# Regrouping the routed images into larger expert batches, with a deeper residual ring and a smaller scratch tile for the output-norm squares

A Trainium2 kernel in raw Bass, reviewed for correctness before it was run.

## The reference

~~~python
import numpy as np
import jax
import jax.numpy as jnp
def _softmax(x, axis=-1):
    return jax.nn.softmax(x, axis=axis)
def _gelu(x):
    return jax.nn.gelu(x, approximate=True)
def _silu(x):
    return jax.nn.silu(x)
def _sigmoid(x):
    return jax.nn.sigmoid(x)
def _layernorm(x, axis=-1, eps=1e-05):
    m = jnp.mean(x, axis=axis, keepdims=True)
    v = jnp.var(x, axis=axis, keepdims=True)
    return (x - m) / jnp.sqrt(v + eps)
def _scatter_add(tgt, idx, src, axis=0):
    return tgt.at[idx].add(src)
def _segment_sum(src, seg, n):
    return jax.ops.segment_sum(src, seg, n)
kernel_name = 'mk_metaformer_d1_conv_nchw256_r2_adef15'
def setup_inputs(seed: int=0):
    np.random.seed(seed)
    _w = jnp.asarray
    def _rec_inputs():
        import jax
        import jax.numpy as jnp
        _gk = jax.random.key(seed)
        x = -0.0003929 + 0.9999 * jax.random.normal(jax.random.fold_in(_gk, 1), (16, 128, 32, 32), jnp.float32)
        return x
    x = _rec_inputs()
    def _L0_conv_setup():
        import jax, jax.numpy as jnp
        import numpy as np
        HEADS = 4
        HEAD_DIM = 32
        DIM = 128
        HIDDEN = HEADS * HEAD_DIM
        SCALE = HEAD_DIM ** (-0.5)
        def rmsnorm(x, g):
            inv = jax.lax.rsqrt(jnp.sum(x * x, axis=1, keepdims=True) + 1e-12)
            return x * inv * (g * x.shape[1] ** 0.5)[None, :, None, None]
        key = jax.random.key(seed)
        k1, k2, k3 = jax.random.split(key, 3)
        b, H, W = (16, 32, 32)
        x = jax.random.normal(k1, (b, DIM, H, W), dtype=jnp.float32)
        W_qkv = jax.random.normal(k2, (3 * HIDDEN, DIM), dtype=jnp.float32) * DIM ** (-0.5)
        W_out = jax.random.normal(k3, (DIM, HIDDEN), dtype=jnp.float32) * HIDDEN ** (-0.5)
        b_out = jnp.zeros((DIM,), dtype=jnp.float32)
        g_norm = jnp.ones((DIM,), dtype=jnp.float32)
        g_out = jnp.ones((DIM,), dtype=jnp.float32)
        return {'x': x, 'W_qkv': W_qkv, 'W_out': W_out, 'b_out': b_out, 'g_norm': g_norm, 'g_out': g_out}
    _L0_conv_all = _L0_conv_setup()
    _L0_conv_in = {k: v for k, v in _L0_conv_all.items() if k in ('W_qkv', 'W_out', 'b_out', 'g_norm', 'g_out')}
    del _L0_conv_all
    def _L0_ffn_setup():
        import jax, jax.numpy as jnp
        import numpy as np
        B, T, D, H, E = (16, 2048, 128, 256, 8)
        key = jax.random.key(seed)
        ks = jax.random.split(key, 5)
        x = jax.random.normal(ks[0], (B, T, D), dtype=jnp.float32)
        gate_w = jax.random.normal(ks[1], (D, E), dtype=jnp.float32) * 0.02
        gate_b = jnp.zeros((E,), dtype=jnp.float32)
        W1 = jax.random.normal(ks[2], (E, D, H), dtype=jnp.float32) * 0.02
        b1 = jnp.zeros((E, H), dtype=jnp.float32)
        W2 = jax.random.normal(ks[3], (E, H, D), dtype=jnp.float32) * 0.02
        b2 = jnp.zeros((E, D), dtype=jnp.float32)
        return {'x': x, 'gate_w': gate_w, 'gate_b': gate_b, 'W1': W1, 'b1': b1, 'W2': W2, 'b2': b2}
    _L0_ffn_all = _L0_ffn_setup()
    _L0_ffn_in = {k: v for k, v in _L0_ffn_all.items() if k in ('gate_w', 'gate_b', 'W1', 'b1', 'W2', 'b2')}
    del _L0_ffn_all
    return {'x': x, 'L0_conv_W_qkv': _L0_conv_in['W_qkv'], 'L0_conv_W_out': _L0_conv_in['W_out'], 'L0_conv_b_out': _L0_conv_in['b_out'], 'L0_conv_g_norm': _L0_conv_in['g_norm'], 'L0_conv_g_out': _L0_conv_in['g_out'], 'L0_ffn_gate_w': _L0_ffn_in['gate_w'], 'L0_ffn_gate_b': _L0_ffn_in['gate_b'], 'L0_ffn_W1': _L0_ffn_in['W1'], 'L0_ffn_b1': _L0_ffn_in['b1'], 'L0_ffn_W2': _L0_ffn_in['W2'], 'L0_ffn_b2': _L0_ffn_in['b2']}
def reference(x, L0_conv_W_qkv, L0_conv_W_out, L0_conv_b_out, L0_conv_g_norm, L0_conv_g_out, L0_ffn_gate_w, L0_ffn_gate_b, L0_ffn_W1, L0_ffn_b1, L0_ffn_W2, L0_ffn_b2):
    import jax
    import jax.numpy as jnp
    def _L0_conv_ref(x, W_qkv, W_out, b_out, g_norm, g_out):
        import jax, jax.numpy as jnp
        import numpy as np
        HEADS = 4
        HEAD_DIM = 32
        DIM = 128
        HIDDEN = HEADS * HEAD_DIM
        SCALE = HEAD_DIM ** (-0.5)
        def rmsnorm(x, g):
            inv = jax.lax.rsqrt(jnp.sum(x * x, axis=1, keepdims=True) + 1e-12)
            return x * inv * (g * x.shape[1] ** 0.5)[None, :, None, None]
        b, c, H, W = x.shape
        n = H * W
        xn = rmsnorm(x, g_norm)
        qkv = jnp.einsum('bchw,oc->bohw', xn, W_qkv)
        qkv = qkv.reshape(b, 3, HEADS, HEAD_DIM, n)
        q, k, v = (qkv[:, 0], qkv[:, 1], qkv[:, 2])
        q = jax.nn.softmax(q, axis=-2)
        k = jax.nn.softmax(k, axis=-1)
        context = jnp.einsum('bhdn,bhen->bhde', k, v)
        out = jnp.einsum('bhde,bhdn->bhen', context, q) * SCALE
        out = out.reshape(b, HIDDEN, H, W)
        out = jnp.einsum('bchw,oc->bohw', out, W_out) + b_out[None, :, None, None]
        return rmsnorm(out, g_out)
    def _L0_ffn_ref(x, gate_w, gate_b, W1, b1, W2, b2):
        import jax, jax.numpy as jnp
        import numpy as np
        B, T, D, H, E = (16, 2048, 128, 256, 8)
        Bb, Tt, Dd = x.shape
        Ee = gate_w.shape[1]
        xf = x.reshape(-1, Dd)
        N = xf.shape[0]
        logits = xf @ gate_w + gate_b
        probs = jax.nn.softmax(logits, axis=-1)
        top2_vals, top2_idx = jax.lax.top_k(probs, 2)
        cw = jnp.zeros((N, Ee), dtype=xf.dtype).at[jnp.arange(N)[:, None], top2_idx].add(top2_vals)
        def step(acc, params):
            w1, bb1, w2, bb2, we = params
            h = jax.nn.gelu(xf @ w1 + bb1, approximate=False)
            y = h @ w2 + bb2
            return (acc + we[:, None] * y, None)
        out, _ = jax.lax.scan(step, jnp.zeros_like(xf), (W1, b1, W2, b2, cw.T))
        return out.reshape(Bb, Tt, Dd)
    def _gn(v, G=32, eps=1e-05):
        B_, C_, H_, W_ = v.shape
        g = v.reshape(B_, G, C_ // G, H_, W_)
        m = jnp.mean(g, axis=(2, 3, 4), keepdims=True)
        s = jnp.var(g, axis=(2, 3, 4), keepdims=True)
        return ((g - m) / jnp.sqrt(s + eps)).reshape(v.shape)
    def _ln_c(v, eps=1e-06):
        m = jnp.mean(v, axis=1, keepdims=True)
        s = jnp.var(v, axis=1, keepdims=True)
        return (v - m) / jnp.sqrt(s + eps)
    def _ln_t(v, eps=1e-05):
        m = jnp.mean(v, axis=-1, keepdims=True)
        s = jnp.var(v, axis=-1, keepdims=True)
        return (v - m) / jnp.sqrt(s + eps)
    def _to_tokens(v):
        B_, C_, H_, W_ = v.shape
        return v.reshape(B_, C_, H_ * W_).transpose(0, 2, 1)
    def _from_tokens(t, like):
        B_, C_, H_, W_ = like.shape
        return t.transpose(0, 2, 1).reshape(B_, C_, H_, W_)
    x = x + _L0_conv_ref(_ln_c(x), L0_conv_W_qkv, L0_conv_W_out, L0_conv_b_out, L0_conv_g_norm, L0_conv_g_out)
    t = _to_tokens(x)
    t = t + _L0_ffn_ref(_ln_t(t), L0_ffn_gate_w, L0_ffn_gate_b, L0_ffn_W1, L0_ffn_b1, L0_ffn_W2, L0_ffn_b2)
    x = _from_tokens(t, x)
    return x
_drawn_inputs = setup_inputs
def setup_inputs(seed=0):
    import zlib
    import numpy as np
    out = dict(_drawn_inputs(seed))
    spreads = {'L0_conv_b_out': (0.0, 0.1),
     'L0_conv_g_norm': (1.0, 0.6),
     'L0_conv_g_out': (1.0, 0.2),
     'L0_ffn_gate_b': (0.0, 0.616),
     'L0_ffn_b1': (0.0, 0.8),
     'L0_ffn_b2': (0.0, 0.515)}
    factors = {'L0_ffn_gate_w': 4.05, 'L0_ffn_W1': 8.0, 'L0_ffn_W2': 8.0}
    for name, (base, spread) in spreads.items():
        noise = np.random.default_rng([zlib.crc32(name.encode()), seed]).standard_normal(out[name].shape)
        drawn = base * np.exp(spread * noise) if base else spread * noise
        out[name] = jnp.asarray(drawn.astype(out[name].dtype))
    for name, factor in factors.items():
        out[name] = (out[name] * factor).astype(out[name].dtype)
    return out
~~~

## The kernel before

This version passed the check below.

Parts that the change does not touch are left out, as marked.

~~~python
from contextlib import ExitStack
import concourse.bass as bass
from concourse import mybir
ALU = mybir.AluOpType
ACT = mybir.ActivationFunctionType
X_AXIS = mybir.AxisListType.X
F32 = mybir.dt.float32
BF16 = mybir.dt.bfloat16
I32 = mybir.dt.int32
P = 128
BATCH, CH, TOK = 16, 128, 1024
TILES = TOK // P
HALF = TOK // 2
HT = HALF // P
HEADS, HEAD_DIM = 4, 32
EXPERTS, HIDDEN = 8, 256
KT = HIDDEN // P
LN_C_EPS, LN_T_EPS, RMS_EPS = 1e-6, 1e-5, 1e-12
DENSE = (BATCH - 1,)
ROUTED = tuple(n for n in range(BATCH) if n not in DENSE)
GROUPS = (1, 2, 2, 3, 3, 3, 1)
MAX_GROUP = max(GROUPS)
FIRST = tuple(ROUTED[sum(GROUPS[:g])] for g in range(len(GROUPS)))
CHUNKS = TOK // 256
ROWS = 256
SUB = ROWS // P
BLOCKS = tuple(2 * TOK * size // ROWS + EXPERTS - 1 for size in GROUPS)
BLOCK0 = tuple(sum(BLOCKS[:g]) for g in range(len(GROUPS)))
MAX_BLOCKS, ALL_BLOCKS = max(BLOCKS), sum(BLOCKS)
MOST = MAX_GROUP * TOK // ROWS
CAP = MAX_GROUP * TOK + ROWS
REGION = EXPERTS * CAP + (EXPERTS - 1) * ROWS
WROW = 2 * HIDDEN + KT + CH + 2
B1_COL, B2_COL = 2 * HIDDEN, 2 * HIDDEN + KT
Q_COL, K_COL, V_COL = EXPERTS, EXPERTS + P, EXPERTS + 2 * P
QKV = V_COL + P
WIDE = P + EXPERTS
F_TILES = ((0, 1, 2), (3, 4, 5), (6, 7))
RING = 6
VALUES = 4
IN_BUFS, OUT_BUFS, PLAN_RING = 3, 3, 3
X1_RING, XF_RING, BACK_RING, YG_RING, OUT_RING = 9, 3, 3, 16, 4
X_RING, TOK_RING, QKV_RING, PAIR_RING = 2, 3, 2, 3
BANKS, Y_BUFS = 4, 2
ROOT, SIZE, AHEAD = 10, 11, 0.15
HALF_EXP = 1595932665.0
NEWTON = (0.703952253 * 2.38924456, 0.703952253)
def group_of(n):
    return max(g for g in range(len(GROUPS)) if FIRST[g] <= n)
def group_of_block(q):
    return max(g for g in range(len(GROUPS)) if BLOCK0[g] <= q)
def sent_before(n):
    return sum(m < n for m in ROUTED)
def last_of(p):
    return FIRST[p] + GROUPS[p] - 1
def jobs():
    found = []
    for q in range(ALL_BLOCKS + 1):
        for n in DENSE:
            for e in range(EXPERTS):
                if DENSE_AHEAD[n][e] == q:
                    found += [(1, n, e, c) for c in range(CHUNKS)]
        if q < ALL_BLOCKS:
            found.append((0, q, 0, 0))
    return found
DENSE_AHEAD = {0: (0, 0, 0, 23, 23, 34, 46, 46), BATCH - 1: (ALL_BLOCKS - BLOCKS[-1],) * 4 + (ALL_BLOCKS,) * 4}
JOBS = jobs()
JOB_OF_BLOCK = {job[1]: b for b, job in enumerate(JOBS) if job[0] == 0}
JOB_OF_CHUNK = {job[1:]: b for b, job in enumerate(JOBS) if job[0] == 1}
WLOADS = [b for b, (dense, _, _, c) in enumerate(JOBS) if not dense or c == 0]
WLOAD_OF = [WLOADS.index(JOB_OF_CHUNK[n, e, 0] if dense else b) for b, (dense, n, e, _) in enumerate(JOBS)]
WLAST = [max(b for b in range(len(JOBS)) if WLOAD_OF[b] == w) for w in range(len(WLOADS))]
JOIN_ORDER = sorted(range(BATCH), key=lambda n: (DENSE_AHEAD[n][-1] if n in DENSE else BLOCK0[group_of(n)] + BLOCKS[0] + 4, n))
JOIN_OF = {(n, h): 2 * i + h for i, n in enumerate(JOIN_ORDER) for h in range(2)}
def lay_out():
    steps, last_part = {}, {}
    def parts(engine, name, lengths, after, more=0.12):
        for i, length in enumerate(lengths):
            part = name + (i,)
            step(engine, part, length, [last_part[name]] if i else after, more)
            last_part[name] = part
    def step(engine, name, length, after, more=0.0, bank=None, done=None, table=None):
        steps[name] = engine, length, more, [a[0] if isinstance(a[0], tuple) else a for a in after], bank, done, table
    def of(name, *index):
        return (name,) + index
    def attention(n):
        a = lambda name, m=n: (name, m)
# ... lines 88 to 126 left out
        for h, size in enumerate((0.71, 0.71, 0.48)):
            step("PE", a(f"F{h}"), size, [a("mix"), a("q_ch1")] + ([a(f"F{h - 1}")] if h else chain("norm0") + (
                [("out", n - X1_RING, 1)] if n >= X1_RING else [])), 0.2, f"F{h}", [a(f"norm{h}")])
            before = [a(f"square{h - 1}")] if h else chain("root_s")
            step("ACT", a(f"square{h}"), 0.25 * len(F_TILES[h]), [a(f"F{h}")] + before, 0.25, table="any")
            before = [a(f"norm{h - 1}")] if h else [a("root_s")] + old("logits", 2)
            step("DVE", a(f"norm{h}"), 0.26 * len(F_TILES[h]) + 0.12, before, 0.1)
# ... lines 134 to 143 left out
        for h in range(2):
            before = [a("xf0")] if h else [a("pair_r")] + chain("xf1")
            if n >= XF_RING and not h:
                m = n - XF_RING
                before += [("D1", m)] if m in DENSE else [("send", m, TILES - 1)]
            step("DVE", a(f"xf{h}"), 1.02, before, 0.1)
        parts("DVE", a("choose"), (0.28, 0.22, 0.22, 0.14, 0.14, 0.14, 0.28 if n in DENSE else 0.14) + ((0.14,) if n in DENSE else ()), [a("exp"), a("first")] + ([("add", n - X1_RING, 1)] if n - X1_RING in ROUTED else []) + (
            [("count", ROUTED[sent_before(n) - 1])] if n in ROUTED and sent_before(n) else []) + (
            [("take", JOB_OF_CHUNK[DENSE[DENSE.index(n) - 1], EXPERTS - 1, CHUNKS - 1])] if n in DENSE[1:] else []))
# ... lines 153 to 163 left out
        if n == last_of(p):
            parts("DVE", of("table", p), (0.18, 0.2, 0.2, 0.18, 0.14, 0.25, 0.45, 0.35, 0.12, 0.09, 0.09, 0.33, 0.33, 0.12), [a("place")] + ([("zero", p - PLAN_RING), ("turn", BLOCK0[p - PLAN_RING + 1] - 1)] if p >= PLAN_RING else [])
                 + ([("add", last_of(p - BACK_RING), 1)] if p >= BACK_RING else []))
            step("SP", of("zero", p), 6.0, [("table", p)] + ([("turn", BLOCK0[p - IN_BUFS + 1] - 1)] if p >= IN_BUFS else []), 2.5)
        for t in range(TILES):
            before = [("send", n, t - 1)] if t else ([("send", ROUTED[sent_before(n) - 1], TILES - 1)] if sent_before(n) else [])
            step("POOL", of("send", n, t), 2.49, [a("place"), a("xf1")] + before + ([("turn", BLOCK0[p - IN_BUFS + 1] - 1)] if p >= IN_BUFS else []), 3.0)
        for t in range(TILES):
            m = sent_before(n)
            h = t // HT
            before = [("add", ROUTED[m - YG_RING // TILES], h)] if 2 * m + h >= YG_RING // HT else []
            before += [("fetch", n, t - 1)] if t else ([("fetch", ROUTED[m - 1], TILES - 1)] if m else [])
            before += [("store", q) for q in range(BLOCK0[p], BLOCK0[p] + BLOCKS[p])][-RING:]
# ... lines 177 to 182 left out
    def join(n):
        for h in range(2):
            i = JOIN_OF[n, h]
            before = [("Y", JOIN_ORDER[(i - 1) // 2], (i - 1) % 2)] if i else []
            before += [("store_out", JOIN_ORDER[(i - OUT_RING) // 2], (i - OUT_RING) % 2)] if i >= OUT_RING else []
            ready = ("take", JOB_OF_CHUNK[n, EXPERTS - 1, 2 * h + 1]) if n in DENSE else ("add", n, h)
            step("PE", of("Y", n, h), 1.8 if n in DENSE else 0.45, before + [ready] + ([("cw_t1", n)] if n in DENSE else []), 0.2, f"Y{h}", [("out", n, h)])
            step("ACT", of("out", n, h), 0.48, [("Y", n, h)] + ([("store_out", JOIN_ORDER[(i - OUT_RING) // 2], (i - OUT_RING) % 2)] if i >= OUT_RING else [])
                 + ([("out", JOIN_ORDER[(i - 1) // 2], (i - 1) % 2)] if i else []), 0.15, table="any")
            step("SP", of("store_out", n, h), 0.45, [("out", n, h)], 3.5)
# ... lines 193 to 242 left out
    for (_, w) in [k for k in steps if k[0] == "wload"][:1]:
        e, length, more, after, bank, done, table = steps["wload", w]
        steps["wload", w] = e, length, more, after + [("b1", 0)], bank, done, table
    e, length, more, after, bank, done, table = steps["load", 0]
    steps["load", 0] = e, length, more, after + [("spare", 0)], bank, done, table
    for name, (engine, length, more, after, bank, done, table) in steps.items():
        steps[name] = engine, length, more, [last_part.get(a, a) for a in after], bank, [last_part.get(a, a) for a in done or ()], table
    return arrange(steps)
def arrange(steps):
# ... lines 252 to 283 left out
    while len(start) < len(steps):
        moved = False
        for e in engines:
# ... lines 287 to 293 left out
            if ready_at[name] > now:
# ... lines 295 to 297 left out
                name = max(short, key=lambda x: (urgency[x], str(x)))
            _, length, more, _, bank, done, kind = steps[name]
            if kind in ("exp", "gelu") and kind != table:
                length, table = length + 1.3, kind
            if bank is not None:
                b = min(open_banks, key=lambda b: holds.get(b, -1.0))
                bank_of[bank_key(name)] = b
# ... lines 305 to 328 left out
START, BANK_OF, ENGINE_OF, END = lay_out()
# ... lines 330 to 339 left out
def build(nc, x, w_qkv, w_out, b_out, g_norm, g_out, gate_w, gate_b, w1, b1, w2, b2, out):
    x_dram = x.rearrange("b c h w -> (b c) (h w)")
    out_dram = out.rearrange("b c h w -> (b c) (h w)")
    rows_in = [nc.dram_tensor(f"rows_in{i}", [REGION, CH], F32, kind="Internal").ap() for i in range(IN_BUFS)]
    rows_out = [nc.dram_tensor(f"rows_out{i}", [MAX_BLOCKS * ROWS, CH], F32, kind="Internal").ap() for i in range(OUT_BUFS)]
    experts = nc.dram_tensor("experts", [EXPERTS * P, WROW], F32, kind="Internal").ap()
    with ExitStack() as ctx:
        def sb(name, shape, dt=F32):
            return ctx.enter_context(nc.sbuf_tensor(name, shape, dt))
        def sem(name):
            return ctx.enter_context(nc.semaphore(name))
        ab = ctx.enter_context(nc.psum_tensor("ab", [P, BANKS, HALF], F32))
        h_ps = ctx.enter_context(nc.psum_tensor("h_ps", [P, 2, HALF], F32))
        y_ps = ctx.enter_context(nc.psum_tensor("y_ps", [P, Y_BUFS, HALF], F32))
# ... lines 354 to 356 left out
        before_bf = sb("before_bf", [P, P], BF16)
        zeros = sb("zeros", [P, ROWS * CH // P])
        head_mask = sb("head_mask", [P, P])
        rank = sb("rank", [P, EXPERTS])
        region_i = sb("region_i", [P, EXPERTS], I32)
        region = sb("region", [P, EXPERTS])
        full_i = sb("full_i", [P, MOST], I32)
        full = sb("full", [P, MOST])
        upto_i = sb("upto_i", [P, EXPERTS, EXPERTS], I32)
        upto = sb("upto", [P, EXPERTS, EXPERTS])
        block_i = sb("block_i", [P, MAX_BLOCKS], I32)
        block_no = sb("block_no", [P, MAX_BLOCKS])
        block_row = sb("block_row", [P, MAX_BLOCKS])
        g_norm_bc = sb("g_norm_bc", [P, P])
        g_out_bc = sb("g_out_bc", [P, P])
        b_out_bc = sb("b_out_bc", [P, WIDE])
        gate_b_bc = sb("gate_b_bc", [P, EXPERTS])
        gate_w_sb = sb("gate_w_sb", [P, EXPERTS])
        gate_c = sb("gate_c", [P, EXPERTS])
        gate_g = sb("gate_g", [P, EXPERTS])
        g_out_col = sb("g_out_col", [P, 1])
        b_out_col = sb("b_out_col", [P, 1])
        b_out_rows = sb("b_out_rows", [P, P])
        w_mean = sb("w_mean", [P, 3])
        wqkv_raw = sb("wqkv_raw", [P, 3, P])
        wqkv_c = sb("wqkv_c", [P, 3, P])
        w_out_raw = sb("w_out_raw", [P, P])
        b1_raw = sb("b1_raw", [EXPERTS * KT, P])
        b1_t = sb("b1_t", [P, EXPERTS * KT])
        wqkv_t = sb("wqkv_t", [P, QKV])
        w_out_t = sb("w_out_t", [P, WIDE])
        x_sb = sb("x_sb", [P, X_RING, TOK])
        x_tok = sb("x_tok", [P, TOK_RING, TILES, CH])
        bn1 = sb("bn1", [P, TILES, 6])
        st1 = sb("st1", [P, 4, TILES])
        spread = sb("spread", [P, PAIR_RING, 2, TILES])
        root = sb("root", [P, PAIR_RING, 2, TILES])
        root_y = sb("root_y", [P, 2, TILES])
        root_t = sb("root_t", [P, 2, 2, TILES])
        inverse = sb("inverse", [P, TILES])
        qkv = sb("qkv", [P, QKV_RING, TILES, QKV + 2])
        gate_x = sb("gate_x", [P, 2, TILES, EXPERTS])
        q_stat = sb("q_stat", [P, 3, TILES * HEADS])
        k_part = sb("k_part", [P, P])
        k_max = sb("k_max", [P, 1])
        k_diag = sb("k_diag", [P, P])
        k_recip = sb("k_recip", [P, 1])
        ctx_d = sb("ctx_d", [P, P])
        ctx_t = sb("ctx_t", [P, P])
        mix = sb("mix", [P, 2, WIDE])
        q_ch = sb("q_ch", [P, 2, TOK])
        square = sb("square", [P, TILES, CH])
        gate_f = sb("gate_f", [P, 2, TILES, EXPERTS])
        ss = sb("ss", [P, TILES])
        power = sb("power", [P, TILES])
        size_y = sb("size_y", [P, TILES])
        size_t = sb("size_t", [P, 2, TILES])
        size_r = sb("size_r", [P, TILES])
        x1_tok = sb("x1_tok", [P, X1_RING, TILES, CH])
        bn2 = sb("bn2", [P, TILES, 6])
        st2 = sb("st2", [P, 5, TILES])
        mean2 = sb("mean2", [P, 2, TILES])
        xf_tok = sb("xf_tok", [P, XF_RING, TILES, CH])
        gate = sb("gate", [P, 6, TILES, EXPERTS])
        gate_stat = sb("gate_stat", [P, 6, TILES])
        pick = sb("pick", [P, MAX_GROUP + 1, 2, TILES, EXPERTS])
        picked = sb("picked", [P, TILES + 1, EXPERTS], BF16)
        place = sb("place", [P, TILES, EXPERTS])
        placed = sb("placed", [P, 2, TILES, EXPERTS])
        start_row = sb("start_row", [P, 2, EXPERTS])
        share = sb("share", [P, X1_RING, 2, TILES])
        row_of = sb("row_of", [P, X1_RING, 2, TILES], I32)
        row_back = sb("row_back", [P, BACK_RING, MAX_GROUP, 2, TILES], I32)
        row_f = sb("row_f", [P, MAX_GROUP, 2, TILES])
        tab = sb("tab", [P, 6, EXPERTS])
        tab_m = sb("tab_m", [P, EXPERTS, MOST])
        tab_e = sb("tab_e", [P, EXPERTS, EXPERTS])
        tab_b = sb("tab_b", [P, 2, MAX_BLOCKS, EXPERTS])
        tab_s = sb("tab_s", [P, 2, MAX_BLOCKS])
        moved = sb("moved", [P, MAX_GROUP, 2, TILES, EXPERTS])
        moved_by = sb("moved_by", [P, MAX_GROUP, 2, TILES])
        plan = sb("plan", [P, PLAN_RING, 2 * MAX_BLOCKS + EXPERTS], I32)
        xb = sb("xb", [P, RING, SUB, CH])
        wb = sb("wb", [P, RING, WROW])
        xt = sb("xt", [P, 2, ROWS])
        hid = sb("hid", [P, 2, KT, ROWS])
        yb = sb("yb", [P, RING, SUB, CH])
        y_rows = sb("y_rows", [P, YG_RING, 2, CH])
        out_sb = sb("out_sb", [P, OUT_RING, HALF])
        x_ch = sb("x_ch", [P, TOK])
        cw = sb("cw", [P, 2, TILES, EXPERTS])
        cw_t = sb("cw_t", [EXPERTS, TOK])
        b2_sb = sb("b2_sb", [EXPERTS, CH])
        s_load_qkv, s_load_small, s_experts = sem("load_qkv"), sem("load_small"), sem("experts_in_dram")
        s_spare = sem("spare_rows_zeroed")
        s_const, s_ident, s_before = sem("const_done"), sem("ident_done"), sem("before_done")
        s_index = sem("index_consts")
# ... lines 454 to 484 left out
        s_stored = [sem(f"block_stored{r}") for r in range(RING)]
        s_fetched = [sem(f"rows_fetched{r}") for r in range(YG_RING)]
        s_scaled, s_half, s_added = sem("rows_weighted"), sem("first_share_added"), sem("both_shares_added")
        s_join, s_out_sb = sem("out_transposed"), sem("out_half_done")
        s_out = [sem(f"out_stored{r}") for r in range(OUT_RING)]
        ST1, ST2, SCORES, FIRST_STEPS, CHOICE, PLACE, PLAN = 5, 4, 2, 3, 7, 4, 13
        WREADY = 6
        POOL_CONSTS = 4 + EXPERTS
        CW = 1
        READ_OUT = {"X0": (s_x_tok, 2, 1), "X1": (s_x_tok, 2, 2), "KT": (s_k_max, 2, 1), "KB": (s_k_sub, 1, 1),
# ... lines 495 to 519 left out
        def all_stored(eng, blocks):
            for r in range(RING):
                eng.wait_ge(s_stored[r], 16 * uses_before(blocks, r))
        def bank(n, name):
            return ab[:, BANK_OF[n, name], :]
        block = ctx.enter_context(nc.Block())
        @block.sync
        def _(sp):
# ... lines 528 to 546 left out
            def load_block(q):
                p = group_of_block(q)
                j, r = q - BLOCK0[p], q % RING
                if j == 0:
                    for m in range(sent_before(FIRST[p]), sent_before(FIRST[p]) + GROUPS[p]):
                        sp.wait_ge(s_sent[m % 4], 256 * (m // 4 + 1))
                    sp.wait_ge(s_zeroed, 16 * EXPERTS * (p + 1))
# ... lines 554 to 564 left out
            def load_weights(w):
# ... lines 566 to 575 left out
                row = row_at[1 + batch_of(q) % 3][j % VALUES]
                sp.dma_start(wb[:, w % RING, 0:B2_COL + CH],
                             experts[bass.ds(row, P), 0:B2_COL + CH]).then_inc(s_wb[w % RING], 16)
            def store_block(q):
                p = group_of_block(q)
# ... lines 581 to 586 left out
            def store_out(n, h):
                half = JOIN_OF[n, h]
                sp.wait_ge(s_out_sb, half + 1)
                sp.dma_start(out_dram[n * P:(n + 1) * P, h * HALF:(h + 1) * HALF],
                             out_sb[:, half % OUT_RING, :]).then_inc(s_out[half % OUT_RING], 16)
            def load_experts():
                wide = experts.rearrange("(e p) w -> e p w", p=P)
                for k in range(KT):
                    sp.dma_start(wide[:, :, HIDDEN + k * CH:HIDDEN + (k + 1) * CH],
                                 w2[:, k * P:(k + 1) * P, :]).then_inc(s_experts, 16)
                sp.dma_start(wide[:, :, 0:HIDDEN], w1).then_inc(s_experts, 16)
                sp.dma_start(wide[:, :, B2_COL:B2_COL + CH],
                             b2.unsqueeze(1).broadcast_to((EXPERTS, P, CH))).then_inc(s_experts, 16)
            def load_b1():
                sp.wait_ge(s_wready, WREADY)
# ... lines 602 to 611 left out
            for what, n, *h in in_order("SP"):
# ... lines 613 to 631 left out
                if what == "store_out":
                    store_out(n, h[0])
            for r in range(OUT_RING):
                sp.wait_ge(s_out[r], 16 * (2 * BATCH // OUT_RING))
        @block.gpsimd
        def _(pool):
# ... lines 638 to 656 left out
            def send(n, t):
# ... lines 658 to 663 left out
                for k in range(2):
                    pool.indirect_dma_start(
                        out=rows_in[p % IN_BUFS],
                        out_offset=bass.IndirectOffsetOnAxis(ap=row_of[:, n % X1_RING, k, t:t + 1], axis=0),
                        in_=xf_tok[:, n % XF_RING, t, :], in_offset=None).then_inc(s_sent[m % 4], 16)
            def fetch(n, t):
                p, m = group_of(n), sent_before(n)
                r = (m * TILES + t) % YG_RING
                if t == 0:
                    pool.wait_ge(s_back, p + 1)
                    all_stored(pool, BLOCK0[p] + BLOCKS[p])
                if t % HT == 0:
                    wait(pool, s_added, m * 2 + t // HT + 1 - YG_RING // HT)
                for k in range(2):
                    pool.indirect_dma_start(
                        out=y_rows[:, r, k, :], out_offset=None, in_=rows_out[p % OUT_BUFS][0:BLOCKS[p] * ROWS, :],
                        in_offset=bass.IndirectOffsetOnAxis(
                            ap=row_back[:, p % BACK_RING, n - FIRST[p], k, t:t + 1], axis=0)
                    ).then_inc(s_fetched[r], 16)
            pool.wait_ge(s_const, POOL_CONSTS)
# ... lines 684 to 689 left out
        def _(act):
# ... lines 691 to 693 left out
            act.dma_start(gate_b_bc[:, :], gate_b.partition_broadcast(P)).then_inc(s_load_small, 16)
            act.dma_start(gate_w_sb[:, :], gate_w).then_inc(s_load_small, 16)
            act.dma_start(g_out_col[:, :], g_out.unsqueeze(1)).then_inc(s_load_small, 16)
            act.dma_start(b_out_col[:, :], b_out.unsqueeze(1)).then_inc(s_load_small, 16)
            act.dma_start(b1_raw[:, :], b1.rearrange("e (k p) -> (e k) p", p=P)).then_inc(s_load_small, 16)
            act.dma_start(b2_sb[:, :], b2).then_inc(s_load_small, 16)
            def attention(what, n):
                for h in [h for h in range(2) if what == f"x_tok{h}"]:
                    if h == 0:
                        wait(act, s_x1, (n - TOK_RING + 1) * 2)
                    act.wait_ge(s_x_tr, n * 2 + h + 1)
                    act.activation(x_tok[:, n % TOK_RING, h * HT:(h + 1) * HT, :].rearrange("p t c -> p (t c)"),
                                   bank(n, f"X{h}"), ACT.Copy).then_inc(s_x_tok, 1)
                for t in [t for t in range(TILES) if what == f"qkv{t}"]:
                    if t == 0:
                        act.wait_ge(s_pair, ROOT * (n + 1))
                        act.wait_ge(s_const, POOL_CONSTS)
                        wait(act, s_gate_x, n - QKV_RING + 1)
                        wait(act, s_c_mm, n - QKV_RING + 1)
                        wait(act, s_q_tr, (n - QKV_RING + 1) * 2)
                    act.wait_ge(s_qkv_mm, n * TILES + t + 1)
                    act.activation(qkv[:, n % QKV_RING, t, 0:QKV], bank(n, f"Q{t}")[:, 0:QKV], ACT.Copy,
                                   scale=root[:, (n - 1) % PAIR_RING, 0, t:t + 1]).then_inc(s_qkv, 1)
                if what == "exp_q":
                    act.wait_ge(s_q_sub, n + 1)
                    q = qkv[:, n % QKV_RING, :, Q_COL:K_COL]
                    act.activation(q, q, ACT.Exp).then_inc(s_exp_q, 1)
                if what == "exp_k":
                    act.wait_ge(s_k_sub, n + 1)
                    k = qkv[:, n % QKV_RING, :, K_COL:V_COL]
                    act.activation(k, k, ACT.Exp).then_inc(s_exp_k, 1)
                for h in [h for h in range(2) if what == f"q_ch{h}"]:
                    act.wait_ge(s_q_tr, n * 2 + h + 1)
                    if h == 0:
                        wait(act, s_fin, (n - 1) * 3)
                    act.activation(q_ch[:, n % 2, h * HALF:(h + 1) * HALF], bank(n, f"T{h}"), ACT.Copy).then_inc(s_q_ch, 1)
                if what == "ctx_t":
                    act.wait_ge(s_ct_mm, n + 1)
                    wait(act, s_m_mm, n)
                    act.activation(ctx_t[:, :], bank(n, "CT")[:, 0:P], ACT.Copy).then_inc(s_ctx_t, 1)
                for h in [h for h in range(3) if what == f"square{h}"]:
                    if h == 0:
                        wait(act, s_size, SIZE * n)
                    act.wait_ge(s_fin, n * 3 + h + 1)
                    for k, t in enumerate(F_TILES[h]):
                        act.activation(square[:, t, :], bank(n, f"F{h}")[:, k * WIDE:k * WIDE + P], ACT.Square,
                                       accum_out=ss[:, t:t + 1]).then_inc(s_ss, 1)
                if what == "exp":
                    act.wait_ge(s_scores, (n + 1) * SCORES)
                    act.activation(gate[:, 2, :, :], gate[:, 1, :, :], ACT.Exp).then_inc(s_gate_exp, 1)
                for h in [h for h in range(2) if what == f"x_ch{h}"]:
                    i = DENSE.index(n)
                    act.wait_ge(s_d_mm, i * 2 + h + 1)
                    if i > 0 and h == 0:
                        act.wait_ge(s_up, JOB_OF_CHUNK[DENSE[i - 1], EXPERTS - 1, CHUNKS - 1] + 1)
                    act.activation(x_ch[:, h * HALF:(h + 1) * HALF], bank(n, f"D{h}"), ACT.Copy).then_inc(s_x_ch, 1)
                for h in [h for h in range(2) if what == f"cw_t{h}"]:
                    i = DENSE.index(n)
                    act.wait_ge(s_w_mm, i * 2 + h + 1)
                    if i > 0 and h == 0:
                        act.wait_ge(s_join, JOIN_OF[DENSE[i - 1], 1] + 1)
                    act.activation(cw_t[:, h * HALF:(h + 1) * HALF], bank(n, f"W{h}")[0:EXPERTS, :], ACT.Copy).then_inc(s_cw_t, 1)
            def weigh(n, t):
                k = sent_before(n) * TILES + t
                r = k % YG_RING
                act.wait_ge(s_fetched[r], 32 * (k // YG_RING + 1))
                for i in range(2):
                    act.activation(y_rows[:, r, i, :], y_rows[:, r, i, :], ACT.Copy,
                                   scale=share[:, n % X1_RING, i, t:t + 1]).then_inc(s_scaled, 1)
            def take_xt(q):
                act.wait_ge(s_bt, q + 1)
                if q >= 2:
                    act.wait_ge(s_up, JOB_OF_BLOCK[q - 2] + 1)
                act.activation(xt[:, q % 2, :], bank(q, "turn")[:, 0:ROWS], ACT.Copy).then_inc(s_xt, 1)
            def gelu(b, k):
                act.wait_ge(s_up, b + 1)
                if k == 0:
                    wait(act, s_down, b - 1)
                act.activation(hid[:, b % 2, k, :], h_ps[:, b % 2, k * ROWS:(k + 1) * ROWS], ACT.Gelu,
                               bias=wb[:, WLOAD_OF[b] % RING, B1_COL + k:B1_COL + k + 1]).then_inc(s_gelu, 1)
            def take_out(n, h):
                half = JOIN_OF[n, h]
                r = half % OUT_RING
                act.wait_ge(s_join, half + 1)
                wait(act, s_out[r], 16 * (half // OUT_RING))
                act.activation(out_sb[:, r, :], bank(n, f"Y{h}"), ACT.Copy).then_inc(s_out_sb, 1)
            for what, n, *i in in_order("ACT"):
                attention(what, n)
                if what == "weigh":
                    weigh(n, i[0])
                if what == "xt":
# ... lines 785 to 791 left out
        def _(dve):
# ... lines 793 to 804 left out
            def center():
# ... lines 806 to 808 left out
                then(dve.tensor_reduce(w_mean[:, :], wqkv_c[:, :, :], X_AXIS, ALU.add), s_wqkv, 2)
                then(dve.tensor_scalar(w_mean[:, :], w_mean[:, :], 1.0 / CH, None, ALU.mult), s_wqkv, 3)
                for j in range(3):
                    dve.tensor_scalar(wqkv_raw[:, j, :], wqkv_c[:, j, :], w_mean[:, j:j + 1], None,
# ... lines 813 to 821 left out
            def attention(what, n, i):
                mine = qkv[:, n % QKV_RING, :, :]
                q_heads = mine[:, :, Q_COL:K_COL].rearrange("p t (h d) -> p t h d", d=HEAD_DIM)
                k = mine[:, :, K_COL:V_COL]
                x1 = x1_tok[:, n % X1_RING, :, :]
                for h in [h for h in range(2) if what == f"bn1_{h}"]:
                    input_stats(n, h, i)
# ... lines 829 to 851 left out
                if what == "k_max" and i == 0:
                    dve.wait_ge(s_kt_mm, n + 1)
                    wait(dve, s_k_max, n * 2)
                    dve.tensor_reduce(k_max[:, :], bank(n, "KT")[:, 0:P], X_AXIS, ALU.max).then_inc(s_k_max, 1)
                if what == "k_max" and i == 1:
                    dve.wait_ge(s_k_max, n * 2 + 1)
                    wait(dve, s_kb_mm, n)
                    dve.tensor_scalar(k_diag[:, :], ident[:, :], k_max[:, 0:1], None, ALU.mult).then_inc(s_k_max, 1)
                if what == "k_shift":
                    dve.wait_ge(s_kb_mm, n + 1)
                    dve.wait_ge(s_k_part, n + 1)
                    dve.tensor_tensor(k, k, bank(n, "KB")[:, 0:P].unsqueeze(1).broadcast_to((P, TILES, P)),
                                      ALU.subtract).then_inc(s_k_sub, 1)
                if what == "q_sum" and i == 0:
# ... lines 866 to 874 left out
                if what == "ctx" and i == 0:
                    dve.wait_ge(s_c_mm, n + 1)
                    wait(dve, s_ctx, n * 2)
                    dve.reciprocal(k_recip[:, :], bank(n, "C")[:, P:P + 1]).then_inc(s_ctx, 1)
                if what == "ctx" and i == 1:
                    dve.wait_ge(s_ctx, n * 2 + 1)
                    wait(dve, s_ct_mm, n)
                    dve.scalar_tensor_tensor(out=ctx_d[:, :], in0=bank(n, "C")[:, 0:P], scalar=k_recip[:, 0:1],
                                             in1=head_mask[:, :], op0=ALU.mult, op1=ALU.mult).then_inc(s_ctx, 1)
                if what == "mix":
                    dve.wait_ge(s_m_mm, n + 1)
                    wait(dve, s_fin, (n - 1) * 3)
                    dve.tensor_tensor(mix[:, n % 2, :], bank(n, "M")[:, 0:WIDE], b_out_bc[:, :],
                                      ALU.add).then_inc(s_mix, 1)
                if what == "root_s":
                    root_of_size(n, i)
                for h in [h for h in range(3) if what == f"norm{h}"]:
                    tiles, count = F_TILES[h], len(F_TILES[h])
                    if h == 0:
                        dve.wait_ge(s_size, SIZE * (n + 1))
                        if n >= X1_RING:
                            dve.wait_ge(s_join, JOIN_OF[n - X1_RING, 1] + 1)
                        wait(dve, s_logits, (n - 1) * 3)
                    sums = bank(n, f"F{h}")
                    for k, t in enumerate(tiles):
                        dve.scalar_tensor_tensor(
                            out=x1_tok[:, n % X1_RING, t, :], in0=sums[:, k * WIDE:k * WIDE + P],
                            scalar=size_r[:, t:t + 1], in1=g_out_bc[:, :], op0=ALU.mult, op1=ALU.mult)
                    dve.tensor_tensor(
                        gate_f[:, n % 2, tiles[0]:tiles[0] + count, :],
                        sums[:, 0:count * WIDE].rearrange("p (t c) -> p t c", c=WIDE)[:, :, P:WIDE],
                        size_r[:, tiles[0]:tiles[0] + count].unsqueeze(2).broadcast_to((P, count, EXPERTS)),
                        ALU.mult).then_inc(s_y, 1)
# ... lines 908 to 942 left out
                for h in [h for h in range(2) if what == f"xf{h}"]:
                    if h == 0:
                        dve.wait_ge(s_pair, ROOT * (n + 3))
                        if n - XF_RING in DENSE:
                            dve.wait_ge(s_d_mm, (DENSE.index(n - XF_RING) + 1) * 2)
                        elif n >= XF_RING:
                            m = sent_before(n - XF_RING)
                            dve.wait_ge(s_sent[m % 4], 256 * (m // 4 + 1))
                    for t in range(h * HT, (h + 1) * HT):
                        last = dve.tensor_scalar(xf_tok[:, n % XF_RING, t, :], x1[:, t, :], mean2[:, n % 2, t:t + 1],
                                                 r2(n)[:, t:t + 1], ALU.subtract, ALU.mult)
                    last.then_inc(s_xf, 1)
# ... lines 955 to 976 left out
            def fold_weights():
                dve.tensor_scalar(g_out_bc[:, :], g_out_bc[:, :], float(CH) ** 0.5, None, ALU.mult).then_inc(s_wready, 1)
                dve.tensor_scalar(b_out_bc[:, 0:P], b_out_bc[:, 0:P], 1.0 / HEADS, None, ALU.mult).then_inc(s_wready, 1)
                dve.tensor_scalar(b_out_rows[:, :], ones[:, :], b_out_col[:, 0:1], None, ALU.mult).then_inc(s_fold, 1)
# ... lines 981 to 991 left out
            def fold_out():
                dve.wait_ge(s_wtr, 3)
                dve.wait_ge(s_wready, 2)
                dve.tensor_copy(w_out_t[:, P:WIDE], h_ps[:, 1, 0:EXPERTS]).then_inc(s_wready, 1)
                dve.tensor_scalar(b_out_bc[:, P:WIDE], h_ps[:, 1, P:WIDE], 1.0 / HEADS, None, ALU.mult).then_inc(s_wready, 1)
                dve.wait_ge(s_wready, WREADY)
            def inverse_root(v, y, t, u, out, step, base, i):
# ... lines 999 to 1117 left out
            def choose(n, i):
# ... lines 1119 to 1130 left out
                if i == 1:
                    wait(dve, s_added, 2 * sent_before(n - X1_RING + 1))
                    dve.reciprocal(share[:, r, 0, :], total)
                    dve.tensor_reduce(second, rest, X_AXIS, ALU.max).then_inc(s_choice, 1)
# ... lines 1135 to 1158 left out
            def find_rows(n, step):
# ... lines 1160 to 1175 left out
                if step == 3:
                    dve.tensor_copy(row_of[:, n % X1_RING, :, :], row_f[:, i, :, :]).then_inc(s_place, 1)
            def make_plan(p, step):
                size, blocks, last = GROUPS[p], BLOCKS[p], FIRST[p] + GROUPS[p] - 1
# ... lines 1180 to 1229 left out
                if step == 13:
                    if p >= BACK_RING:
                        dve.wait_ge(s_added, sent_before(FIRST[p - BACK_RING + 1]) * 2)
                    dve.tensor_tensor(row_back[:, p % BACK_RING, 0:size, :, :].rearrange("p i k t -> p (i k t)"),
                                      moved_by[:, 0:size, :, :].rearrange("p i k t -> p (i k t)"),
# ... lines 1235 to 1289 left out
        def _(pe):
# ... lines 1291 to 1421 left out
            def prepare_small():
# ... lines 1423 to 1425 left out
                pe.transpose(h_ps[:, 1, P:P + n_b1], b1_raw[:, :], ident[0:n_b1, 0:n_b1])
                pe.matmul(h_ps[:, 1, 2 * P:P + WIDE], ones[:, :], gate_w_sb[:, :], start=True, stop=True).then_inc(s_wtr, 1)
            def fold_gate_out():
                pe.wait_ge(s_fold, 3)
                pe.wait_ge(s_wready, 4)
                pe.matmul(h_ps[:, 1, 0:EXPERTS], w_out_raw[:, :], gate_g[:, :], start=True, stop=True)
                pe.matmul(h_ps[:, 1, P:WIDE], b_out_rows[:, :], gate_g[:, :], start=True, stop=True).then_inc(s_wtr, 1)
            for what, n, *h in in_order("PE"):
                attention(what, n)
# ... lines 1435 to 1449 left out
_INS = ['x', 'L0_conv_W_qkv', 'L0_conv_W_out', 'L0_conv_b_out', 'L0_conv_g_norm', 'L0_conv_g_out',
        'L0_ffn_gate_w', 'L0_ffn_gate_b', 'L0_ffn_W1', 'L0_ffn_b1', 'L0_ffn_W2', 'L0_ffn_b2']
_OUTS = [((16, 128, 32, 32), 'float32')]
def kernel(**inputs):
# ... lines 1454 to 1459 left out
    for name in _INS:
        a = _np.ascontiguousarray(inputs[name])
        arrays[f"in_{name}_dram"] = a
        args.append(nc.dram_tensor(f"in_{name}_dram", a.shape, _mybir.dt.from_np(a.dtype), kind="ExternalInput").ap())
    for i, (shape, dtype) in enumerate(_OUTS):
        dt = _mybir.dt.from_np(_np.dtype(dtype))
        args.append(nc.dram_tensor(f"out_{i}_dram", shape, dt, kind="ExternalOutput").ap())
# ... lines 1467 to 1471 left out
~~~

## The change

The routed images are gathered into six groups, (1, 2, 3, 4, 4, 1), instead of seven, so fewer padding blocks run through the experts: 162 blocks replace 169. The ring of residual tiles grows from 9 to 10 images so that attention can run ahead of the larger groups. The elementwise output of the Square activations is never read, since only the `accum_out` sums matter, so its scratch shrinks from one slice per tile to a single [P, CH] tile. That pays for most of the added SBUF.

~~~diff
--- before.py
+++ after.py
@@ -17,9 +17,9 @@
 KT = HIDDEN // P
 LN_C_EPS, LN_T_EPS, RMS_EPS = 1e-6, 1e-5, 1e-12
 DENSE = (BATCH - 1,)
 ROUTED = tuple(n for n in range(BATCH) if n not in DENSE)
-GROUPS = (1, 2, 2, 3, 3, 3, 1)
+GROUPS = (1, 2, 3, 4, 4, 1)
 MAX_GROUP = max(GROUPS)
 FIRST = tuple(ROUTED[sum(GROUPS[:g])] for g in range(len(GROUPS)))
 CHUNKS = TOK // 256
 ROWS = 256
@@ -38,9 +38,9 @@
 F_TILES = ((0, 1, 2), (3, 4, 5), (6, 7))
 RING = 6
 VALUES = 4
 IN_BUFS, OUT_BUFS, PLAN_RING = 3, 3, 3
-X1_RING, XF_RING, BACK_RING, YG_RING, OUT_RING = 9, 3, 3, 16, 4
+X1_RING, XF_RING, BACK_RING, YG_RING, OUT_RING = 10, 3, 3, 16, 4
 X_RING, TOK_RING, QKV_RING, PAIR_RING = 2, 3, 2, 3
 BANKS, Y_BUFS = 4, 2
 ROOT, SIZE, AHEAD = 10, 11, 0.15
 HALF_EXP = 1595932665.0
@@ -404,9 +404,9 @@
         ctx_d = sb("ctx_d", [P, P])
         ctx_t = sb("ctx_t", [P, P])
         mix = sb("mix", [P, 2, WIDE])
         q_ch = sb("q_ch", [P, 2, TOK])
-        square = sb("square", [P, TILES, CH])
+        square = sb("square", [P, CH])
         gate_f = sb("gate_f", [P, 2, TILES, EXPERTS])
         ss = sb("ss", [P, TILES])
         power = sb("power", [P, TILES])
         size_y = sb("size_y", [P, TILES])
@@ -735,9 +735,9 @@
                     if h == 0:
                         wait(act, s_size, SIZE * n)
                     act.wait_ge(s_fin, n * 3 + h + 1)
                     for k, t in enumerate(F_TILES[h]):
-                        act.activation(square[:, t, :], bank(n, f"F{h}")[:, k * WIDE:k * WIDE + P], ACT.Square,
+                        act.activation(square[:, :], bank(n, f"F{h}")[:, k * WIDE:k * WIDE + P], ACT.Square,
                                        accum_out=ss[:, t:t + 1]).then_inc(s_ss, 1)
                 if what == "exp":
                     act.wait_ge(s_scores, (n + 1) * SCORES)
                     act.activation(gate[:, 2, :, :], gate[:, 1, :, :], ACT.Exp).then_inc(s_gate_exp, 1)
~~~

## The check

The check is the build for the chip, then a run in the instruction-level simulator with its race detector on. The run must end, and the outputs must be finite and agree with the reference within bounds. The ways it can end:

A. it passes
B. a data race: two accesses to the same memory (SBUF, PSUM or DRAM) that nothing orders, a PSUM bank conflict among them
C. a semaphore race: a wait that different increments can meet, or an increment or clear that is not ordered with a wait and can change what the wait sees
D. deadlock or hang: instructions wait on each other for ever, whether the build finds the cycle, the simulator stops, or the run times out
E. NaN or inf turns up in an output or on the way
F. wrong values: finite, but they differ from the reference by more than the check allows
G. a read of memory that was never written or still holds another tile's data, or an access out of bounds
H. the build refuses the kernel: no space, an operand or instruction that the hardware rules do not allow, or a check of the builder such as low-precision accumulation
I. the chip stops the program with an error

## The review, before the run

**Group tables.** The sizes sum to 15, which equals `len(ROUTED)`. `FIRST` becomes 0, 1, 3, 6, 10, 14. `BLOCKS` becomes 15, 23, 31, 39, 39, 15 and `BLOCK0` becomes 0, 15, 38, 69, 108, 147. `MAX_BLOCKS` is 39 and `MOST` is 16, which covers one expert taking all 4096 tokens of a group. `CAP` is 4352, so a full expert still has its 256 zero rows. `rows_out` has 9984 rows, and the `fetch` slice `0:BLOCKS[p] * ROWS` stays inside it. Row numbers stay below 36608, exact in fp32. Safe.

**Join order.** Image 13 has key 127, dense image 15 has 162 and image 14 has 166. That is the same relative order as before.

**SBUF.** The visible tensors came to about 204.6 KB per partition before, plus the few constants not shown. The sixteenth kilobyte-scale changes are x1_tok +4096, pick, tab_b and moved +512 each, smaller tables about +960, and square −3584. The net is about +3.0 KB, for roughly 209 KB against about 212,800 bytes. It fits.

**x1 ring.** Image n reuses the slot of n−10 after `dve.wait_ge(s_join, JOIN_OF[n - X1_RING, 1] + 1)`. Image 13 needs image 3 (group 2) and image 15 needs image 5 (group 2). Neither waits on its own or a later group, so no cycle shows. `share` and `row_of` share the modulus, and `choose` waits on `s_added` for the same image.

**s_sent.** Four images of a group land on four distinct semaphores. `xf` waits for image n−3 to be sent before image n is sent, so image m+4 cannot add to `s_sent[m % 4]` before image m is complete.

**pick.** There are MAX_GROUP+1 = 5 slots. The first reuse of a group's slot is still one image after that group's last, the same slack as with three-image groups and four slots. The guarding lines are not shown, but the relation is unchanged.

**Plan, in/out and back rings.** All are expressed through `BLOCK0`, `FIRST` and `GROUPS`. Bank assignment and issue order are regenerated by `lay_out()`. A hidden hard-coded assumption is possible but not visible.

**square.** This place deserves the least trust. Before, the eight activations of one image wrote eight disjoint slices, `square[:, t, :]`. Reuse by the next image was ordered by `wait(act, s_size, SIZE * n)`: DVE had consumed the `ss` sums, so the earlier activations had completed.

Now all eight write `square[:, :]`. Inside `for k, t in enumerate(F_TILES[h])` there is no wait, so for h=0 tiles 0, 1 and 2 write the same 512 bytes per partition back to back. Across h the only wait is `act.wait_ge(s_fin, n * 3 + h + 1)`, a PE count that says nothing about the previous Square finishing. Each activation increments `s_ss`, but ACT never waits on it here. Only the crossing to the next image is ordered.

These are write-after-write pairs on one engine with only program order between them. ScalarE's queue is FIFO, yet the Trainium skill's "ScalarE: Activation LUTs" page measures back-to-back ACTIVATEs overlapping by about 93 ns, so the next can start before the previous completes. The kernel itself orders same-engine reuse elsewhere: `wait(dve, s_k_max, n * 2)` before `k_max` is rewritten, and `wait(dve, s_ctx, n * 2)` before `k_recip`. The values would be right, since `square` is never read and `ss[:, t:t + 1]` is a separate column per tile. A detector that requires a semaphore between overlapping writes would still report it. `last.then_inc(s_xf, 1)` covering earlier DVE writes shows that in-order completion is credited, but not that a later start is ordered after an earlier completion. No line closes this suspicion.

**Numerics.** Routing, weights and sums are unchanged by grouping. No new uninitialised read is visible.

Chances: A 0.38, B 0.50, C 0.01, D 0.05, E 0.01, F 0.01, G 0.01, H 0.03, I 0.00.

Forecast: B

## The result

The version failed with a data race.

~~~text
RaceCondition: Single-core race (core 0)
WRITE(square) without proper synchronization with prior op WRITE(square) which is Activation instruction #37, but this WRITE is only synchronized with Activation instructions through #34.
Prior Instruction I-5268 : ACT Activation wait:S[attention_out]>=1 out=[dt.float32@square_set:[[128, 128], [1, 128]], dt.float32@ss_set:[[8, 128], [1, 1]]] in=[dt.float32@ab_set+512:[[2048, 128], [1, 128]], 0, 1, 0] func=ActivationFunctionType.Square  update:S[square_sum]++1
Current Instruction I-5269 : ACT Activation out=[dt.float32@square_set:[[128, 128], [1, 128]], dt.float32@ss_set+1:[[8, 128], [1, 1]]] in=[dt.float32@ab_set+648:[[2048, 128], [1, 128]], 0, 1, 0] func=ActivationFunctionType.Square  update:S[square_sum]++1
~~~

## The repair

A later version passed the same check. Against the failing version:

~~~diff
--- before.py
+++ after.py
@@ -399,19 +399,19 @@
         q_stat = sb("q_stat", [P, 3, TILES * HEADS])
         k_part = sb("k_part", [P, P])
         k_max = sb("k_max", [P, 1])
         k_diag = sb("k_diag", [P, P])
         k_recip = sb("k_recip", [P, 1])
         ctx_d = sb("ctx_d", [P, P])
         ctx_t = sb("ctx_t", [P, P])
         mix = sb("mix", [P, 2, WIDE])
         q_ch = sb("q_ch", [P, 2, TOK])
-        square = sb("square", [P, CH])
+        square = sb("square", [P, TILES, CH])
         gate_f = sb("gate_f", [P, 2, TILES, EXPERTS])
         ss = sb("ss", [P, TILES])
         power = sb("power", [P, TILES])
         size_y = sb("size_y", [P, TILES])
         size_t = sb("size_t", [P, 2, TILES])
         size_r = sb("size_r", [P, TILES])
         x1_tok = sb("x1_tok", [P, X1_RING, TILES, CH])
         bn2 = sb("bn2", [P, TILES, 6])
         st2 = sb("st2", [P, 5, TILES])
@@ -730,19 +730,19 @@
                 if what == "ctx_t":
                     act.wait_ge(s_ct_mm, n + 1)
                     wait(act, s_m_mm, n)
                     act.activation(ctx_t[:, :], bank(n, "CT")[:, 0:P], ACT.Copy).then_inc(s_ctx_t, 1)
                 for h in [h for h in range(3) if what == f"square{h}"]:
                     if h == 0:
                         wait(act, s_size, SIZE * n)
                     act.wait_ge(s_fin, n * 3 + h + 1)
                     for k, t in enumerate(F_TILES[h]):
-                        act.activation(square[:, :], bank(n, f"F{h}")[:, k * WIDE:k * WIDE + P], ACT.Square,
+                        act.activation(square[:, t, :], bank(n, f"F{h}")[:, k * WIDE:k * WIDE + P], ACT.Square,
                                        accum_out=ss[:, t:t + 1]).then_inc(s_ss, 1)
                 if what == "exp":
                     act.wait_ge(s_scores, (n + 1) * SCORES)
                     act.activation(gate[:, 2, :, :], gate[:, 1, :, :], ACT.Exp).then_inc(s_gate_exp, 1)
                 for h in [h for h in range(2) if what == f"x_ch{h}"]:
                     i = DENSE.index(n)
                     act.wait_ge(s_d_mm, i * 2 + h + 1)
                     if i > 0 and h == 0:
                         act.wait_ge(s_up, JOB_OF_CHUNK[DENSE[i - 1], EXPERTS - 1, CHUNKS - 1] + 1)
~~~

## Which parts matter

Each of these was run through the same check:

- only the part of the repair at lines 408 to 408 (from `square = sb("square", [P, CH])`) of the failing version: was refused by the build ("AssertionError: activation free size mismatch: AP[0] has 1024 elements per partition, AP[1] has 128 elements per partition /   line 1467, in kernel: build(nc, *args) /   line 689, in build: @block.scalar")
- only the part of the repair at lines 739 to 739 (from `act.activation(square[:, :], bank(n, f"F{h}")[:, k * WIDE:k * WIDE + P`) of the failing version: was refused by the build ("IndexError: too many indices for AP: access pattern is 2-dimensional, but 3 were indexed /   line 1467, in kernel: build(nc, *args) /   line 689, in build: @block.scalar")

## Why

The fault is the pair of changed lines around `square`. The declaration became `square = sb("square", [P, CH])`. The activation became `act.activation(square[:, :], bank(n, f"F{h}")[:, k * WIDE:k * WIDE + P], ACT.Square,` inside `for k, t in enumerate(F_TILES[h])`. Every trip of that loop now writes the same 128 floats per partition, and the loop holds no wait.

The message names the first such pair, and its numbers place it. The prior instruction waits for `S[attention_out]>=1`. The wait in front of the loop is `act.wait_ge(s_fin, n * 3 + h + 1)`, which equals 1 only for n = 0 and h = 0. The declaration of `s_fin` is left out, but the other wait there, `wait(act, s_size, SIZE * n)`, has multiples of 11 and cannot give 1.

Instruction I-5268 writes `ss_set` at column 0 and reads `ab_set+512`. Instruction I-5269 writes `ss_set+1` and reads `ab_set+648`. The difference of 136 is `WIDE`, one step of k. So the pair is k = 0 and k = 1 of `F_TILES[0]`, tiles 0 and 1 of the first image.

Both outputs read `square_set:[[128, 128], [1, 128]]`, the same bytes. The second instruction carries no wait at all. The detector says the second write is "only synchronized with Activation instructions through #34", while the earlier write is #37. Program order on ScalarE is not accepted here as ordering two overlapping writes. Each Square increments `s_ss`, but ACT does not wait on it between the two.

Before the change, the same instructions wrote `square[:, t, :]`, eight disjoint slices per image, so no pair within an image overlapped. The next image's writes come after `wait(act, s_size, SIZE * n)`, and that version passed.

The repair puts back `square = sb("square", [P, TILES, CH])` and `act.activation(square[:, t, :], ...`. This removes the overlap itself, so it is a cure and not a mask. The two lines form one repair. With the declaration alone the build refused "AP[0] has 1024 elements per partition, AP[1] has 128 elements per partition". With the index alone it refused "access pattern is 2-dimensional, but 3 were indexed". Neither run says which line matters more; each only shows that shape and index must agree.

The other edits, `GROUPS = (1, 2, 3, 4, 4, 1)` and `X1_RING` = 10, have nothing to do with the failure. They stay in the repaired version, which passes. That version also shows the larger ring fits in SBUF without the 3584 bytes per partition that the smaller scratch saved.

The evidence does not settle whether the crossings between h = 0, 1 and 2 would also have been reported. Bank reuse on the left-out PE lines might order some of them, and the printed message shows one pair. Keeping the single tile and waiting on `s_ss` before each Square is another possible cure, at the price of a stall per tile; it was not run.

## On a chip

On the code shown, only the checker objects: nothing printed reads `square`, and each Square accumulates into its own column `ss[:, t:t + 1]`, so the order in which the discarded squares land cannot change a result. The skill pages say ScalarE's queue is strict FIFO and that back-to-back ACTIVATEs overlap, but they do not measure two overlapping ScalarE writes, and no chip run is shown.

## The review in hindsight

The review forecast B and named the right buffer. The deciding step was "Inside `for k, t in enumerate(F_TILES[h])` there is no wait, so for h=0 tiles 0, 1 and 2 write the same 512 bytes per partition back to back." The reported pair, tiles 0 and 1, is among these. It then separated correct values from correct ordering, and supported the ordering rule from the kernel's own habit of waiting on its own engine before rewriting `k_max` and `k_recip`.

One statement goes further than the visible code: "Only the crossing to the next image is ordered." The PE waits for reuse of the `F` banks are left out, and they may order some crossings between h values. The forecast did not rest on it.

The regrouping was cleared by arithmetic on blocks, ring slots and join order, and the repaired version confirms that, since it keeps `GROUPS` and `X1_RING` and passes.

## What to carry to other kernels

When a scratch output is shrunk because nobody reads it, check who writes it twice: here two overlapping ScalarE writes with no semaphore wait between them were reported as a race, although nothing printed reads the data. A per-instruction increment is not an order unless the engine that makes the next write waits on it first, directly or through another engine. If a change removes an index from a destination, list the instructions that now share bytes and find the wait between each neighbouring pair.
